# A change to a kernel

A Trainium2 kernel in raw Bass. Each change is traced through the code before it is run; then its result is given, and at the end why.

## The inputs

From the reference program:

~~~python
kernel_name = 'mk_adaln_d2_jaxref_r8_2b1cf7'
~~~

The reference program's inputs, by name, type and shape:

~~~text
L0_attn_query: float32 [4, 1024, 128]
L0_attn_Wq: float32 [128, 128]
L0_attn_bq: float32 [128]
L0_attn_Wk: float32 [128, 128]
L0_attn_bk: float32 [128]
L0_attn_Wv: float32 [128, 128]
L0_attn_bv: float32 [128]
L0_attn_Wo: float32 [128, 128]
L0_attn_bo: float32 [128]
L0_ffn_Wr: float32 [128, 8]
L0_ffn_br: float32 [8]
L0_ffn_W1: float32 [8, 128, 512]
L0_ffn_b1: float32 [8, 512]
L0_ffn_W2: float32 [8, 512, 128]
L0_ffn_b2: float32 [8, 128]
L0_c: float32 [4, 128]
L0_wmod: float32 [128, 768]
L1_attn_Wd_q_w: float32 [128, 64]
L1_attn_Wd_q_b: float32 [64]
L1_attn_Wu_q_w: float32 [64, 128]
L1_attn_Wu_q_b: float32 [128]
L1_attn_Wq_r_w: float32 [64, 128]
L1_attn_Wq_r_b: float32 [128]
L1_attn_Wk_r_w: float32 [128, 128]
L1_attn_Wk_r_b: float32 [128]
L1_attn_Wd_kv_w: float32 [128, 64]
L1_attn_Wd_kv_b: float32 [64]
L1_attn_Wu_k_w: float32 [64, 128]
L1_attn_Wu_k_b: float32 [128]
L1_attn_Wu_v_w: float32 [64, 128]
L1_attn_Wu_v_b: float32 [128]
L1_attn_Wo_w: float32 [128, 128]
L1_attn_Wo_b: float32 [128]
L1_ffn_router_w: float32 [16, 128]
L1_ffn_gate_up_proj: float32 [16, 128, 256]
L1_ffn_down_proj: float32 [16, 128, 128]
L1_ffn_shared_gate_w: float32 [512, 128]
L1_ffn_shared_up_w: float32 [512, 128]
L1_ffn_shared_down_w: float32 [128, 512]
L1_c: float32 [4, 128]
L1_wmod: float32 [128, 768]
~~~

## The kernel

This version passes the check below. Parts that the changes do not touch are left out, as marked.

~~~python
from contextlib import ExitStack
import concourse.bass as bass
import numpy as np
from concourse import mybir
F32, BF16, I32 = mybir.dt.float32, mybir.dt.bfloat16, mybir.dt.int32
ALU = mybir.AluOpType
ACT = mybir.ActivationFunctionType
AX = mybir.AxisListType
P = 128
B, L = 4, 1024
TB = L // P
NT = B * TB
H, HD = 16, 8
# ... lines 14 to 21 left out
SA, CA, GA, SB, CB, GB = range(6)
# ... lines 23 to 30 left out
    def __init__(self, eng, sem, base=0):
        self.eng, self.sem, self.base, self.n = eng, sem, base, 0
# ... lines 33 to 38 left out
class Names:
    turn, halves, lasting = 0, (), ()
# ... lines 41 to 43 left out
        cls.turn, cls.halves, cls.lasting = 0, (free[LASTING:LASTING + HALF], free[LASTING + HALF:]), free[:LASTING]
# ... lines 45 to 57 left out
    def sb(self, name, shape, dt=F32):
        return self.ctx.enter_context(self.nc.sbuf_tensor(self.prefix + name, shape, dt))
    def ps(self, name, shape, dt=F32):
        return self.ctx.enter_context(self.nc.psum_tensor(self.prefix + name, shape, dt))
    def sem(self, name):
        self.sems.append(self.nc.alloc_semaphore(self.prefix + name, next(self.numbers)))
        return self.sems[-1]
def wait_apart(eng, sem, value, least=1):
# ... lines 66 to 77 left out
def bounded_gate_on(eng, link, M, tmp, l, g):
    gv, s, a = M.mod[:, l, :, g * P:(g + 1) * P], tmp[:, 0:B, :], tmp[:, B:2 * B, :]
    link(eng.tensor_scalar(s, gv, 0.0, 2.0, ALU.is_ge, ALU.mult))
    link(eng.tensor_scalar(s, s, -1.0, None, ALU.add))
    link(eng.tensor_tensor(a, s, gv, ALU.mult))
    link(eng.tensor_scalar(a, a, 0.25, None, ALU.max))
    link(eng.tensor_tensor(gv, s, a, ALU.mult))
def variance_and_mean(dve, link, M, tiles, var_ready, sign=1.0):
    st, d, v, mean = M.stats[:, tiles, :], M.ln_d[:, tiles], M.ln_v[:, tiles], M.mean[:, tiles]
    link(dve.tensor_tensor(d, st[:, :, 1], st[:, :, 4], ALU.subtract))
    link(dve.scalar_tensor_tensor(out=v, in0=d, scalar=P / 4.0, in1=d, op0=ALU.mult, op1=ALU.mult))
# ... lines 89 to 93 left out
def turn_order():
# ... lines 95 to 105 stand in the diff
            order += [("xT", b + 2, 0), ("xT", b + 2, 1)]
    return {use: u for u, use in enumerate(order)}
def phase_front(nc, D, M):
    at = turn_order()
    with Names(nc, "fr_") as n:
        ld_c, ld_x, ld_qkv, ld_o, ld_later = n.sem("ld_c"), [n.sem(f"ld_x{b}") for b in range(B)], n.sem("ld_qkv"), n.sem("ld_o"), n.sem("ld_later")
        sig_exp, dve_step, pool_step, sc_ready = n.sem("sig_exp"), n.sem("dve_step"), n.sem("pool_step"), n.sem("sc_ready")
        col_mm, modcol_ready, mod_mm, mod_out, mod_ready = n.sem("col_mm"), n.sem("modcol_ready"), n.sem("mod_mm"), n.sem("mod_out"), n.sem("mod_ready")
        stats_ready, rstd_ready, norm1, norm2_dve, norm2_act = (n.sem("stats_ready"), n.sem("rstd_ready"), n.sem("norm1"),
# ... lines 115 to 124 left out
        psC = [n.ps(f"psC{i}", [P, 512]) for i in range(3)]
        wmod0, cT = n.sb("wmod0", [P, 6 * P]), n.sb("cT", [P, 2, B])
        e, sc, scb0 = n.sb("sig_e", [P, 2, B]), n.sb("silu_c", [P, 2, B]), n.sb("silu_c_bc", [P, B, P])
        tmp = n.sb("tmp", [P, 2 * B, P])
        var_d, nmr = n.sb("var_d", [P, TB]), n.sb("nmr", [P, NT])
        hT, hT2 = n.sb("hT", [P, L]), n.sb("hT2", [P, L])
# ... lines 131 to 138 left out
        ctx, ctxT = n.sb("ctx", [P, TB, P]), n.sb("ctxT", [P, L])
# ... lines 140 to 146 left out
        later = [
            (M.wmod1, D["wmod"][:, 1, :]), (M.wr0, D["wr0"]), (M.br0, D["br0"].partition_broadcast(P)),
            (M.tri, D["tri"]), (M.lane, D["lane"].partition_broadcast(P)), (M.idents, D["idents"].partition_broadcast(P)),
            (M.tiles, D["tiles"].partition_broadcast(P)), (M.pcol, D["pcol"]), (M.ip1, D["ip1"].partition_broadcast(P)),
# ... lines 151 to 162 left out
        with nc.Block() as block:
            @block.sync
            def _(sp):
# ... lines 166 to 185 left out
                sp.wait_ge(ld_later, 16 * (len(later) - EARLY_LOADS))
            @block.gpsimd
            def _(pool):
                link = Link(pool, pool_step)
                def first_rstd(b):
                    pool.wait_ge(var_ready, 1 if b == 0 else 2)
                    pool.tensor_tensor(M.rstd[:, tiles_of(b)], M.ln_v[:, tiles_of(b)], M.half[:, 0:TB], ALU.pow).then_inc(rstd_ready, 1)
                def second_rstd(b):
                    v, mean, r = M.ln_v[:, tiles_of(b)], M.mean[:, tiles_of(b)], M.rstd[:, tiles_of(b)]
                    if b < B - 1:
                        pool.wait_ge(stats_ready, b + 1)
                        st = M.stats[:, tiles_of(b), :]
                        link(pool.tensor_tensor(var_d[:], st[:, :, 1], st[:, :, 4], ALU.subtract))
                        pool.tensor_tensor(mean, st[:, :, 1], st[:, :, 4], ALU.add)
                        link(pool.tensor_tensor(v, var_d[:], var_d[:], ALU.mult))
                        link(pool.tensor_scalar(v, v, P / 4.0, None, ALU.mult))
                        pool.tensor_scalar(mean, mean, 0.5, None, ALU.mult)
                        link(pool.tensor_tensor(v, v, st[:, :, 2], ALU.add))
                        link(pool.tensor_tensor(v, v, st[:, :, 5], ALU.add))
                        link(pool.tensor_scalar(v, v, 1.0 / P, LN_EPS, ALU.mult, ALU.add))
                    else:
                        pool.wait_ge(var_ready, 3)
# ... lines 208 to 218 stand in the diff
                link(pool.tensor_tensor(bog[:], M.bo0[:].unsqueeze(1).to_broadcast([P, B, P]), ga, ALU.mult))
                def add_bias(b):
# ... lines 221 to 231 stand in the diff
                link = Link(dve, dve_step)
                def stats(tiles):
                    for i in tiles:
# ... lines 235 to 249 left out
                def normalise1(b):
                    dve.wait_ge(rstd_ready, b + 1)
                    for t in range(TB):
                        i = b * TB + t
                        ins = dve.tensor_scalar(M.h[:, i, :], M.x[:, i, :], M.mean[:, i:i + 1], M.rstd[:, i:i + 1], ALU.subtract, ALU.mult)
                        if t % 4 == 3:
                            ins.then_inc(norm1, 1)
                def normalise2(b):
                    dve.wait_ge(rstd_ready, B + b + 1)
# ... lines 259 to 269 left out
                def context(b, g):
                    t0, t1 = groups[g]
# ... lines 272 to 297 left out
                def modulate(b):
                    hb = M.h[:, tiles_of(b), :]
                    dve.wait_ge(mod_ready, 1)
                    dve.wait_ge(t_mm, at["hT", b, 1] + 1)
# ... lines 302 to 304 left out
                def add_output(b, j):
# ... lines 306 to 308 left out
                    dve.tensor_tensor(xj, xj, psC[j][:].rearrange("p (t f) -> p t f", t=4), ALU.add).then_inc(x_added, 1)
# ... lines 310 to 324 left out
                dve.tensor_copy(scb0[:], sc[:, 0, :].unsqueeze(2).to_broadcast([P, B, P])).then_inc(sc_ready, 1)
# ... lines 326 to 330 left out
                normalise1(0)
# ... lines 332 to 334 left out
                variance(slice(TB, NT), first_stats(3))
# ... lines 336 to 342 stand in the diff
                        if b == 0:
                            dve.wait_ge(ld_o, 16 * (len(outer) + EARLY_LOADS))
                        summary(b)
                    if ahead:
                        bias_kv(b + 1, 0)
                        bias_kv(b + 1, 1)
                    if now:
                        for g in range(NG):
                            context(b, g)
                    if ahead:
# ... lines 353 to 367 stand in the diff
                        add_output(b, 1)
# ... lines 369 to 376 left out
            def _(act):
# ... lines 378 to 395 left out
                def turn_context(b, j):
                    ps = turned("ctxT", b, j)
                    if b >= 1:
                        act.wait_ge(o_mm, 2 * (b - 1) + j + 1)
                    act.activation(ctxT[:, cols[j]], ps[:], ACT.Copy).then_inc(t_out, 1)
# ... lines 401 to 418 left out
                def normalise2(b):
                    act.wait_ge(rstd_ready, B + b + 1)
# ... lines 421 to 426 left out
                def modulation(u):
                    b, (c0, c1) = mod_parts(u)
                    act.wait_ge(mod_mm, u + 1)
                    act.activation(M.mod[:, 0, b, c0:c1], psC[u % 3][:, 0:c1 - c0], ACT.Copy).then_inc(mod_out, 1)
# ... lines 431 to 437 left out
                for b in range(-1, B + 1):
                    now, ahead = 0 <= b < B, b + 1 < B
# ... lines 440 to 456 stand in the diff
                        turn_hT(b + 2, 0)
                        turn_hT(b + 2, 1)
            @block.tensor
            def _(pe):
# ... lines 461 to 465 left out
                def turn(kind, b, j):
                    ps = bank(kind, b, j)
                    for t in range(4):
                        i = 4 * j + t
                        if kind == "ctxT":
                            if t == 0:
                                pe.wait_ge(ctx_ready, NG * b + (2 if j == 0 else 3))
                            src = ctx[:, i, :]
                        else:
                            if t == 0 and kind == "xT":
                                pe.wait_ge(norm1, 2 * b + j + 1)
                            elif t == 0:
                                pe.wait_ge(norm2_act if j else norm2_dve, b + 1)
                            src = M.h[:, b * TB + i, :]
                        mm = pe.transpose(ps[:, t * P:(t + 1) * P], src, M.ident[:])
                    mm.then_inc(t_mm, 1)
                def logits(b):
                    ps = bank("logits", b, 0)
                    pe.wait_ge(t_out, at["hT", b, 1] + 1)
# ... lines 485 to 487 left out
                def queries(b, j):
                    k = 2 * b + j
                    pe.wait_ge(t_out, at["xT", b, j] + 1)
                    if k >= 1:
                        pe.wait_ge(q_act, k)
                    pe.matmul(psQ[:], M.wq0[:], hT[:, cols[j]], start=True, stop=True).then_inc(q_mm, 1)
# ... lines 494 to 514 left out
                def numerators(b, g):
# ... lines 516 to 523 left out
                    t0, t1 = groups[g]
# ... lines 525 to 527 left out
                def output(b, j):
                    if b == 0 and j == 0:
                        pe.wait_ge(wog_ready, 1)
                    pe.wait_ge(t_out, at["ctxT", b, j] + 1)
# ... lines 532 to 542 left out
                for u in range(2 * B):
                    b, (c0, c1) = mod_parts(u)
                    if u >= 3:
                        pe.wait_ge(mod_out, u - 2)
                    pe.matmul(psC[u % 3][:, 0:c1 - c0], scb0[:, b, :], wmod0[:, c0:c1], start=True, stop=True).then_inc(mod_mm, 1)
# ... lines 548 to 552 left out
                for b in range(-1, B + 1):
                    now, ahead = 0 <= b < B, b + 1 < B
# ... lines 555 to 559 left out
                    if now:
                        for g in range(NG):
                            numerators(b, g)
                    if ahead:
# ... lines 564 to 579 stand in the diff
                        logits(b - 1)
                    if b + 2 < B:
                        turn("xT", b + 2, 0)
                        turn("xT", b + 2, 1)
class Dispatch:
    def __init__(self, n, M, E, NS, psR, psN, psI, ohlo):
        self.M, self.E, self.NS, self.psR, self.psN, self.psI, self.ohlo = M, E, NS, psR, psN, psI, ohlo
# ... lines 587 to 591 left out
        self.t1, self.oh = n.sb("t1", [P, NT, E]), n.sb("oh", [P, NT, E], BF16)
# ... lines 593 to 609 left out
        link(dve.scalar_tensor_tensor(out=self.t1[:], in0=hit[:], scalar=-64.0,
                                      in1=self.per_expert(self.M.idents[:, 0:self.E]), op0=ALU.mult, op1=ALU.add))
        link(dve.tensor_reduce(self.first[:], self.t1[:], AX.X, ALU.min))
    def choose(self, dve, link):
        dve.tensor_tensor(self.oh[:], self.t1[:], self.per_tile(self.first[:]), ALU.is_equal).then_inc(self.oh_ready, 1)
# ... lines 615 to 633 left out
        link(dve.scalar_tensor_tensor(out=self.t1[:], in0=self.per_expert(self.starts[:]), scalar=float(P),
                                      in1=self.psR[:, 0:NT * self.E].rearrange("p (t e) -> p t e", e=self.E),
                                      op0=ALU.mult, op1=ALU.add))
# ... lines 637 to 640 left out
    def tiles(self, dve, link):
        M, NS = self.M, self.NS
        link(dve.tensor_scalar(self.hii[:], M.slot[:], P.bit_length() - 1, None, ALU.arith_shift_right))
        link(dve.tensor_copy(self.hif[:], self.hii[:]))
        link(dve.scalar_tensor_tensor(out=self.lof[:], in0=self.hif[:], scalar=-float(P), in1=self.posf[:],
                                      op0=ALU.mult, op1=ALU.add))
# ... lines 647 to 658 left out
    def owners(self, dve, link):
        NS = self.NS
# ... lines 661 to 665 left out
    def sources(self, dve, link):
        NS = self.NS
        dve.wait_ge(self.inv_mm, 1)
        link(dve.tensor_scalar(self.tile_row[:], self.psI[:, NS:2 * NS], float(P), -float(P), ALU.mult, ALU.add))
        link(dve.scalar_tensor_tensor(out=self.tile_row[:], in0=self.tile_row[:], scalar=0.0, in1=self.psI[:, 0:NS],
                                      op0=ALU.max, op1=ALU.add))
# ... lines 672 to 690 left out
GT = 4
LAG_T, LAG_Y = 3, 4
RING = 4
WINDOW = 3
def phase_ffn0(nc, D, M):
    E, NS = E0, NS0
    with Names(nc, "f0_") as n:
# ... lines 698 to 700 left out
        mod_mm, mod_out = n.sem("mod_mm"), n.sem("mod_out")
        got = [n.sem(f"got{i}") for i in range(NS // GT)]
# ... lines 703 to 715 left out
        tmp = n.sb("tmp", [P, 2 * B, P])
# ... lines 717 to 721 left out
        with nc.Block() as block:
# ... lines 723 to 731 left out
            def _(pool):
# ... lines 733 to 759 stand in the diff
            def _(act):
                def modulated(b):
                    act.wait_ge(mod_mm, b + 1)
                    act.activation(M.mod[:, 1, b, :], mod_ps[b % 2][:, 0:6 * P], ACT.Copy).then_inc(mod_out, 1)
                act.wait_ge(shifted, 1)
                act.activation(disp.t1[:], disp.t1[:], ACT.Exp).then_inc(exp_done, 1)
                for b in range(B):
                    modulated(b)
                for k in range(NS + LAG_T):
                    q = k // GT
                    if k < NS and k % GT == 0:
# ... lines 771 to 773 left out
                        act.activation(xT[q % 2][:].rearrange("p t e -> p (t e)"), psX[q % 2][:], ACT.Copy).then_inc(xT_ready, 1)
# ... lines 775 to 781 left out
            def _(dve):
# ... lines 783 to 785 left out
                dve.tensor_tensor(disp.t1[:], lg[:], disp.per_tile(disp.first[:]), ALU.subtract).then_inc(shifted, 1)
# ... lines 787 to 891 left out
NGRP = B * H // QUAD
KC = L // P
# ... lines 894 to 899 left out
VC = QUAD * (HD + 1)
STORES = (3, 4)
# ... lines 902 to 906 left out
def load_group(sp, M, g, a):
# ... lines 908 to 911 left out
    sp.dma_start(M.V[a][:, :, 0:VC], M.v_rows[g]).then_inc(M.group_in[a], 16)
def declare_heads(M, n):
    M.Q = [n.sb(f"Q{i}", [P, 2, L], BF16) for i in range(NBUF)]
    M.K = [n.sb(f"K{i}", [P, 2, L], BF16) for i in range(NBUF)]
    M.V = [n.sb(f"V{i}", [P, KC, VC + VW], F32) for i in range(NBUF)]
    M.mx = [n.sb(f"mx{i}", [P, QUAD, 4]) for i in range(2)]
    M.mr = n.sb("mr", [P, QUAD * 4])
    M.mp = n.sb("mp", [P, P // (QUAD * 4), QUAD * 4], BF16)
# ... lines 920 to 922 left out
    return 0 if v == 0 else score_at((v - 1) * KC + TURN, QUAD - 1) + 1
# ... lines 924 to 933 stand in the diff
        gathered = [n.sem(f"gathered{i}") for i in range(NM)]
# ... lines 935 to 938 left out
        full_ready, part1, rest1, part2, part3 = ([n.sem(f"{x}{q}") for q in "qk"] for x in ("full_ready", "part1_", "rest1_", "part2_", "part3_"))
        qk_stored, v_stored = M.qk_stored, M.v_stored
        ones, nmr, bvs = n.sb("ones", [MROWS, L], BF16), n.sb("nmr", [P, NT]), n.sb("bvs", [P, P])
        late = [M.attn[:, u, :] for u in range(BORROWED, 2 * NGRP)]
        rope, weighed = M.attn[:, BORROWED:BORROWED + 4, :].rearrange("p (a c) t -> p a (c t)", a=2), \
            M.attn[:, BORROWED + 4:BORROWED + 6, :].rearrange("p c (t e) -> p (c t) e", e=P)
# ... lines 945 to 952 stand in the diff
        psT, psC = psA[1][:, 0:512], psA[1][:, 512:1024]
# ... lines 954 to 965 left out
        def store(eng, b, qk):
            eng.wait_ge(part3[qk], 2 * b + 2)
# ... lines 968 to 974 stand in the diff
                sp.dma_start(rope, D["rope"]).then_inc(ld, 16)
# ... lines 976 to 980 left out
                sp.wait_ge(ld_ones, 16 * 4 * NBUF)
                for b in range(B):
                    if b == 1:
                        for qk in range(2):
                            sp.wait_ge(qk_stored[qk], 16 * STORES[qk])
                        sp.wait_ge(v_stored, 16 * 4)
                        for a in range(NBUF):
# ... lines 988 to 994 stand in the diff
                    a, half = (v // 2) % NBUF, v % 2
# ... lines 996 to 1004 left out
                for v in range(NUNITS):
                    maxima(v)
                    if v == 0:
                        for qk in range(2):
                            sp.wait_ge(M.qk_stored[qk], 16 * STORES[qk] * B)
                        sp.wait_ge(M.v_stored, 16 * 4 * B)
                    g = v // 2 + 2
                    if v % 2 == 0 and NBUF <= g < NGRP:
                        sp.wait_ge(pv_done, 2 * GSTEPS * (g - NBUF + 1))
# ... lines 1014 to 1016 left out
# ... lines 1017 to 1029 stand in the diff
                def half(m):
# ... lines 1031 to 1060 stand in the diff
                    if v >= 1:
# ... lines 1062 to 1066 left out
                    link(pool.tensor_tensor(mr[:], mr[:], mp[:, 0, :], ALU.subtract))
                    link(pool.tensor_tensor(mp[:, 1, :], mr[:], zero, ALU.add))
                    pool.tensor_tensor(mp[:, 2, :], mr[:], mp[:, 1, :], ALU.subtract).then_inc(m_split, 1)
            @block.vector
# ... lines 1071 to 1080 stand in the diff
                    link(ins)
                    xb = M.x[:, t0:t1, :]
                    link(dve.tensor_tensor(xb, xb, weighed[:, t0 % TB:t0 % TB + w, :], ALU.add))
                    for i in range(t0, t1):
                        ins = dve.bn_stats(M.stats[:, i, :], M.x[:, i, :])
                    st, d, v, mean = M.stats[:, t0:t1, :], M.ln_d[:, t0:t1], M.ln_v[:, t0:t1], M.mean[:, t0:t1]
                    link(ins)
                    dve.tensor_tensor(mean, st[:, :, 1], st[:, :, 4], ALU.add)
                    link(dve.tensor_tensor(d, st[:, :, 1], st[:, :, 4], ALU.subtract))
                    dve.tensor_scalar(mean, mean, -0.5, None, ALU.mult)
                    link(dve.scalar_tensor_tensor(out=v, in0=d, scalar=P / 4.0, in1=d, op0=ALU.mult, op1=ALU.mult))
                    link(dve.tensor_tensor(v, v, st[:, :, 2], ALU.add))
                    link(dve.tensor_tensor(v, v, st[:, :, 5], ALU.add))
                    dve.tensor_scalar(v, v, 1.0 / P, LN_EPS, ALU.mult, ALU.add).then_inc(var_ready, 1)
                def rotate(m, qk):
                    u, a, s = psR[qk]
                    bu, j = 1 + 3 * qk, slice((m % 2) * 512, (m % 2) * 512 + 512)
                    dve.wait_ge((u_mm, k_mm)[qk], m + 1)
                    dve.scalar_tensor_tensor(out=ras[qk], in0=a, scalar=M.bcol1[:, bu + 1:bu + 2], in1=rope[:, 0, j],
                                             op0=ALU.add, op1=ALU.mult).then_inc(dve_step, 1)
                    link.n += 1
                    link(dve.scalar_tensor_tensor(out=rbs[qk], in0=s, scalar=M.bcol1[:, bu + 2:bu + 3], in1=rope[:, 1, j],
                                                  op0=ALU.add, op1=ALU.mult))
                def whole(m, qk):
                    u, bu = psR[qk][0], 1 + 3 * qk
                    link(dve.tensor_tensor(ras[qk], ras[qk], rbs[qk], ALU.add))
                    if m >= 1:
                        dve.wait_ge(rest1[qk], m)
# ... lines 1109 to 1115 stand in the diff
                dve.tensor_tensor(M.bo1[:], M.bo1[:], psR[1][0][:, 0:P], ALU.add).then_inc(bv_ready, 1)
                combine(0)
                combine(1)
                dve.wait_ge(ld, 16)
                for m in range(NM):
# ... lines 1121 to 1135 stand in the diff
                    for t in range(2):
# ... lines 1137 to 1140 left out
                        dve.tensor_reduce(mx[v % 2][:, h, qt:qt + 1], psA[t][:], AX.X, ALU.max).then_inc(a_max, 1)
# ... lines 1142 to 1148 stand in the diff
                        i = 4 * m + t
                        ins = act.activation(xn[m % 2][:, t, :], M.x[:, i, :], ACT.Identity, bias=nmr[:, i:i + 1], scale=M.rstd[:, i:i + 1])
                    ins.then_inc(xn_ready, 1)
                def modulated(m):
# ... lines 1153 to 1155 left out
                    act.activation(hT[m % 2], psT, ACT.Identity, bias=M.modcol[:, 1, 0, m // 2:m // 2 + 1],
                                   scale=M.modcol[:, 1, 1, m // 2:m // 2 + 1]).then_inc(hT_ready, 1)
                def reduced(m):
                    act.wait_ge(ct_mm, m + 1)
# ... lines 1160 to 1177 stand in the diff
                reduced(0)
                for m in range(NM):
                    if m + 1 < NM:
                        modulated(m + 1)
                    values(m)
# ... lines 1183 to 1191 stand in the diff
                    if v >= 1:
                        act.wait_ge(m_stored, 16 * v)
# ... lines 1194 to 1199 stand in the diff
                    if s >= 2:
# ... lines 1201 to 1212 left out
            def _(pe):
                def turn(m):
                    pe.wait_ge(xn_ready, m + 1)
                    if m >= 1:
                        pe.wait_ge(ct_ready, m)
                    for t in range(4):
                        mm = pe.transpose(psT[:, t * P:(t + 1) * P], xn[m % 2][:, t, :], M.ident[:])
                    mm.then_inc(xn_T, 1)
                def reduce(m):
                    pe.wait_ge(hT_ready, m + 1)
                    pe.matmul(psT, M.wd1[:], hT[m % 2], start=True, stop=True).then_inc(ct_mm, 1)
# ... lines 1224 to 1269 left out
                def turn(v):
                    k = turn_at(v)
                    if k >= 3:
                        pe.wait_ge(s_out, k - 2)
                    pe.wait_ge(m_split, v + 1)
                    pe.transpose(psS[k % 3][:].bitcast(BF16)[:, 0:P], mp[:].rearrange("p c m -> p (c m)"),
                                 M.identb[:]).then_inc(s_mm, 1)
# ... lines 1277 to 1316 left out
def phase_output1(nc, D, M):
    with Names(nc, "o1_") as n:
        num_T, ctx_ready, ctx_T, ctxT_ready = n.sem("num_T"), n.sem("ctx_ready"), n.sem("ctx_T"), n.sem("ctxT_ready")
        o_mm, added, wog_ready, pool_step, dve_step = n.sem("o_mm"), n.sem("added"), n.sem("wog_ready"), n.sem("pool_step"), n.sem("dve_step")
        bog_added, stats_ready, rstd_ready = n.sem("bog_added"), n.sem("stats_ready"), n.sem("rstd_ready")
        var_d = n.sb("var_d", [P, TB])
        psN = [n.ps(f"psN{i}", [P, 1024]) for i in range(2)]
        psC = [n.ps(f"psC{i}", [P, 512]) for i in range(2)]
# ... lines 1325 to 1329 left out
        ctxT = [n.sb(f"ctxT{i}", [P, 2 * P]) for i in range(2)]
        with nc.Block() as block:
            @block.gpsimd
            def _(pool):
                link = Link(pool, pool_step)
                def rstd(b):
                    tiles = slice(b * TB, (b + 1) * TB)
                    st, v, mean, r = M.stats[:, tiles, :], M.ln_v[:, tiles], M.mean[:, tiles], M.rstd[:, tiles]
                    pool.wait_ge(stats_ready, b + 1)
                    link(pool.tensor_tensor(var_d[:], st[:, :, 1], st[:, :, 4], ALU.subtract))
                    pool.tensor_tensor(mean, st[:, :, 1], st[:, :, 4], ALU.add)
                    link(pool.tensor_tensor(v, var_d[:], var_d[:], ALU.mult))
                    link(pool.tensor_scalar(v, v, P / 4.0, None, ALU.mult))
                    pool.tensor_scalar(mean, mean, -0.5, None, ALU.mult)
                    link(pool.tensor_tensor(v, v, st[:, :, 2], ALU.add))
                    link(pool.tensor_tensor(v, v, st[:, :, 5], ALU.add))
                    link(pool.tensor_scalar(v, v, 1.0 / P, LN_EPS, ALU.mult, ALU.add))
                    link(pool.tensor_tensor(r, v, M.half[:, tiles], ALU.pow))
                    pool.tensor_tensor(M.nmr[:, tiles], mean, r, ALU.mult).then_inc(rstd_ready, 1)
# ... lines 1349 to 1436 left out
        self.M, self.banks = M, banks
# ... lines 1438 to 1451 left out
        M, c, f = self.M, k // FCS, k % FCS
# ... lines 1453 to 1497 left out
        M = self.M
# ... lines 1499 to 1506 left out
def phase_ffn1(nc, D, M):
    E, NS, NC = E1, NS1, 2 * B
    with Names(nc, "f1_") as n:
        var_ready, rstd_ready = n.sem("var_ready"), n.sem("rstd_ready")
# ... lines 1511 to 1515 left out
        got = [n.sem(f"got{i}") for i in range(WINDOW + 1)]
# ... lines 1517 to 1520 left out
        gathered = [n.sem(f"gathered{i}") for i in range(WINDOW + 1)]
# ... lines 1522 to 1541 left out
        with nc.Block() as block:
# ... lines 1543 to 1563 left out
            def _(pool):
# ... lines 1565 to 1584 left out
                for i in range(NT):
# ... lines 1586 to 1589 left out
                    pool.indirect_dma_start(
                        out=M.h[:, i, :], out_offset=None, in_=M.result1[:, :],
                        in_offset=bass.IndirectOffsetOnAxis(ap=M.slot[:, i:i + 1], axis=0)).then_inc(gathered[c % len(gathered)], 16)
# ... lines 1593 to 1743 left out
            def _(pe):
                def turn(b):
                    for j in range(2):
                        if b == B - 2:
                            pe.wait_ge(norm_act, 1)
                        elif b == B - 1:
                            pe.wait_ge(norm_dve, j + 1)
                            if j == 1:
                                pe.wait_ge(norm_act, 2)
                        if b >= 1:
                            pe.wait_ge(hT_ready, 2 * (b - 1) + j + 1)
                        for t in range(4):
                            mm = pe.transpose(psT[j][:, t * P:(t + 1) * P], M.h[:, b * TB + 4 * j + t, :], M.ident[:])
                        mm.then_inc(h_T, 1)
# ... lines 1758 to 1837 left out
def program(nc, D, out):
    D["out"] = out
    Names.start(nc)
    with Names(nc) as M:
        declare(nc, M)
        with Names(nc) as rows:
            M.h = rows.sb("h", [P, NT, P])
            with Names(nc) as heads:
                declare_heads(M, heads)
                M.qk_stored, M.v_stored = [M.sem(f"qk_stored{i}") for i in range(2)], M.sem("v_stored")
                M.group_in = [M.sem(f"group_in{i}") for i in range(NBUF)]
                with Names(nc) as layer0:
                    declare_experts0(M, layer0)
                    M.wmod1, M.scb1 = layer0.sb("wmod1", [P, 6 * P]), layer0.sb("scb1", [P, B, P])
# ... lines 1852 to 1855 left out
                    M.attn = attended.sb("attn", [P, NGRP * 2, 512])
# ... lines 1857 to 1862 left out
def declare(nc, M):
    M.x = M.sb("x", [P, NT, P])
    M.stats = M.sb("stats", [P, NT, 6])
    M.ln_d, M.ln_v = M.sb("ln_d", [P, NT]), M.sb("ln_v", [P, NT])
    M.mean, M.rstd, M.half = M.sb("mean", [P, NT]), M.sb("rstd", [P, NT]), M.sb("half", [P, NT])
    M.mod = M.sb("mod", [P, 2, B, 6 * P])
    M.modcol = M.sb("modcol", [P, 2, 4, B])
    M.trib, M.onesb, M.laneb = M.sb("trib", [P, P], BF16), M.sb("onesb", [P, P], BF16), M.sb("laneb", [P, P], BF16)
    M.nmr = M.sb("nmr_l1", [P, NT])
    M.gate, M.zeros = M.sb("gate", [P, NT]), M.sb("zeros", [P, P])
    M.slot, M.expert = M.sb("slot", [P, NT], I32), M.sb("expert", [1, NS1], I32)
    M.result1 = nc.dram_tensor("result1", [NS1 * P, P], F32).ap()
    M.hrows0 = nc.dram_tensor("hrows0", [NT * P, P], F32).ap()
    M.result0 = nc.dram_tensor("result0", [NS0 * P, P], F32).ap()
    M.gidx = M.sb("gidx", [P, NS1], I32)
    M.lane, M.pcol, M.ip1 = M.sb("lane", [P, P]), M.sb("pcol", [P, 1]), M.sb("ip1", [P, NT])
    M.h_stored = M.sem("h_stored")
    M.qk_rows = [nc.dram_tensor(f"{x}_rows", [B * H, KROWS, L], BF16).ap() for x in "qk"]
    M.v_rows = nc.dram_tensor("v_rows", [NGRP, P, KC, VC], F32).ap()
    M.m_rows = nc.dram_tensor("m_rows", [2, MROWS * QUAD * 4, P], BF16).ap()
    M.ident, M.identb = M.sb("ident", [P, P]), M.sb("identb", [P, P], BF16)
    M.wq0, M.wkv0, M.wo0 = M.sb("wq0", [P, P]), M.sb("wkv0", [P, 2 * P]), M.sb("wo0", [P, P])
    M.bq0, M.bkv0, M.bo0 = M.sb("bq0", [P, 1]), M.sb("bkv0", [P, 2 * P]), M.sb("bo0", [P, P])
    M.blockmask, M.headmask = M.sb("blockmask", [P, P]), M.sb("headmask", [P, H])
    M.tri = M.sb("tri", [P, P])
    M.idents, M.tiles = M.sb("idents", [P, E1]), M.sb("tiles", [P, NS1])
    M.wr0, M.br0 = M.sb("wr0", [P, E0]), M.sb("br0", [P, E0])
    M.wd1, M.wuq1, M.wukv1, M.wkr1 = (M.sb("wd1", [P, 2 * DR]), M.sb("wuq1", [P, 3 * P]),
                                      M.sb("wukv1", [P, 2 * P]), M.sb("wkr1", [P, 2 * P]))
    M.bcol1 = M.sb("bcol1", [P, 8])
    M.wo1, M.bo1 = M.sb("wo1", [P, P]), M.sb("bo1", [P, P])
    M.wr1 = M.sb("wr1", [P, E1])
def declare_experts0(M, n):
    M.w10, M.w20 = n.sb("w10", [P, E0, F0]), n.sb("w20", [P, E0, FC0, P])
    M.b10, M.b20 = n.sb("b10", [P, E0, F0]), n.sb("b20", [P, E0, P])
def declare_experts1(M, n):
    M.wgu1, M.wdn1 = n.sb("wgu1", [P, E1, 2 * F1]), n.sb("wdn1", [P, E1, P])
    M.wsg1, M.wsd1 = n.sb("wsg1", [P, 2 * FS]), n.sb("wsd1", [P, FCS, P])
# ... lines 1901 to 1959 left out
~~~

## The check

Each version is built for the chip and then run in the instruction-level simulator with its race detector on. The run must end, and the outputs must be finite and agree with the reference within bounds. A version can fail by a data race, a semaphore race, a deadlock, NaN or inf, wrong values, a read of memory that it has not written, or a refusal by the build. The simulator fills memory that was never written with NaN and refuses most reads of bytes that still belong to an earlier tile.

## Change 1, to the kernel above

~~~diff
--- before.py
+++ after.py
@@ -95,11 +95,9 @@
     order = [("xT", 0, 0), ("xT", 0, 1)]
     for b in range(-1, B + 1):
         if 0 <= b < B:
-            order.append(("ctxT", b, 0))
+            order += [("ctxT", b, 0), ("ctxT", b, 1)]
         if 0 <= b - 1:
             order += [("hT", b - 1, 0), ("hT", b - 1, 1)]
-        if 0 <= b < B:
-            order.append(("ctxT", b, 1))
         if 0 <= b - 1:
             order.append(("logits", b - 1, 0))
         if b + 2 < B:
@@ -208,11 +206,10 @@
                     link(pool.tensor_tensor(r, v, M.half[:, 0:TB], ALU.pow))
                     link(pool.tensor_tensor(nmr[:, tiles_of(b)], mean, r, ALU.mult))
                     pool.tensor_scalar(nmr[:, tiles_of(b)], nmr[:, tiles_of(b)], -1.0, None, ALU.mult).then_inc(rstd_ready, 1)
-                first_rstd(0)
+                for b in range(B):
+                    first_rstd(b)
                 pool.wait_ge(mod_out, 2 * B)
                 bounded_gate_on(pool, link, M, tmp, 0, GA)
-                for b in range(1, B):
-                    first_rstd(b)
                 pool.wait_ge(ld_o, 16 * (len(outer) + EARLY_LOADS))
                 ga = M.mod[:, 0, :, GA * P:(GA + 1) * P]
                 pool.tensor_tensor(wog[:], M.wo0[:].unsqueeze(1).to_broadcast([P, B, P]), ga, ALU.mult).then_inc(wog_ready, 1)
@@ -221,11 +218,13 @@
                     pool.wait_ge(norm1, 2 * b + 2)
                     xb = M.x[:, tiles_of(b), :]
                     pool.tensor_tensor(xb, xb, bog[:, b, :].unsqueeze(1).to_broadcast([P, TB, P]), ALU.add).then_inc(bog_added, 1)
-                for b in range(B):
+                for b in range(B - 1):
                     add_bias(b)
                 cb = M.mod[:, 0, :, CB * P:(CB + 1) * P]
                 pool.tensor_scalar(cb, cb, 1.0, None, ALU.add).then_inc(mod_ready, 1)
-                for b in range(B):
+                second_rstd(0)
+                add_bias(B - 1)
+                for b in range(1, B):
                     second_rstd(b)
             @block.vector
             def _(dve):
@@ -336,7 +335,6 @@
                 dve.tensor_copy(M.scb1[:], sc[:, 1, :].unsqueeze(2).to_broadcast([P, B, P]))
                 dve.tensor_copy(M.sc1[:], sc[:, 1, :])
                 dve.tensor_copy(M.identb[:], M.ident[:])
-                normalise1(1)
                 for b in range(-1, B + 1):
                     now, ahead = 0 <= b < B, b + 1 < B
                     if now:
@@ -353,15 +351,13 @@
                         bias_kv(b + 1, 2)
                         bias_kv(b + 1, 3)
                         positive_k(b + 1, 0)
+                    if b + 2 < B:
+                        normalise1(b + 2)
                     if b >= 1:
                         normalise2(b - 1)
-                    if b == -1:
-                        normalise1(2)
                     if ahead:
                         positive_q(b + 1)
                         positive_k(b + 1, 1)
-                    if b == -1:
-                        normalise1(3)
                     if now:
                         add_output(b, 0)
                         second_stats(b, 0)
@@ -440,17 +436,18 @@
                     if ahead:
                         exponent_k(b + 1, 0)
                         exponent_q(b + 1, 0)
+                    if now:
+                        turn_context(b, 0)
+                    if ahead:
                         exponent_k(b + 1, 1)
                         exponent_q(b + 1, 1)
+                    if now:
+                        turn_context(b, 1)
                     if b >= 1:
                         normalise2(b - 1)
-                    if now:
-                        turn_context(b, 0)
                     if b >= 1:
                         turn_hT2(b - 1, 0)
                         turn_hT2(b - 1, 1)
-                    if now:
-                        turn_context(b, 1)
                     if b >= 1:
                         keep_logits(b - 1)
                     if b + 2 < B:
@@ -564,16 +561,17 @@
                         queries(b + 1, 0)
                         keys(b + 1, 2)
                         keys(b + 1, 3)
-                        queries(b + 1, 1)
                     if now:
                         turn("ctxT", b, 0)
-                    if b >= 1:
-                        turn("hT", b - 1, 0)
-                        turn("hT", b - 1, 1)
+                    if ahead:
+                        queries(b + 1, 1)
                     if now:
                         turn("ctxT", b, 1)
                         output(b, 0)
                         output(b, 1)
+                    if b >= 1:
+                        turn("hT", b - 1, 0)
+                        turn("hT", b - 1, 1)
                     if b >= 1:
                         if b == 1:
                             pe.wait_ge(ld_o, 16 * (len(outer) + EARLY_LOADS))
@@ -733,27 +731,22 @@
                 link = Link(pool, pool_step)
                 pool.wait_ge(M.h_stored, 16 * B)
                 pool.wait_ge(disp.idx_ready, 1)
-                def later_gates(q):
-                    if q == WINDOW + 1:
-                        bounded_gate_on(pool, link, M, tmp, 0, GB)
-                        pool.wait_ge(mod_out, B)
-                    if q == WINDOW + 2:
-                        cb = M.mod[:, 1, :, CB * P:(CB + 1) * P]
-                        link(pool.tensor_scalar(cb, cb, 1.0, None, ALU.add))
-                        bounded_gate_on(pool, link, M, tmp, 1, GA)
-                    if q == WINDOW + 3:
-                        bounded_gate_on(pool, link, M, tmp, 1, GB)
                 for k in range(NS):
                     q = k // GT
                     if k % GT == 0:
-                        if q == 2:
-                            pool.wait_ge(got[1], 16 * GT)
-                        later_gates(q)
+                        if q >= 2 and q % 2 == 0:
+                            pool.wait_ge(got[q - 1], 16 * GT)
                         if q >= WINDOW:
                             pool.wait_ge(x_T, q - WINDOW + 1)
                     pool.indirect_dma_start(
                         out=row_tile(k), out_offset=None, in_=M.hrows0[:, :],
                         in_offset=bass.IndirectOffsetOnAxis(ap=M.gidx[:, k:k + 1], axis=0)).then_inc(got[q], 16)
+                bounded_gate_on(pool, link, M, tmp, 0, GB)
+                pool.wait_ge(mod_out, B)
+                cb = M.mod[:, 1, :, CB * P:(CB + 1) * P]
+                link(pool.tensor_scalar(cb, cb, 1.0, None, ALU.add))
+                bounded_gate_on(pool, link, M, tmp, 1, GA)
+                bounded_gate_on(pool, link, M, tmp, 1, GB)
                 for s in got:
                     pool.wait_ge(s, 16 * GT)
             @block.scalar
@@ -924,10 +917,7 @@
 def head_at(s, j):
     return (1, 3, 0, 2)[j] if s + AHEAD < NSTEPS else (1, 0, 3, 2)[j]
 def phase_project_attention1(nc, D, M):
-    NM = 2 * B
-    pieces = [(0, 4), (4, 8)] + [(b * TB, (b + 1) * TB) for b in range(1, B)]
-    piece_of = [0, 1] + [1 + m // 2 for m in range(2, NM)]
-    AHEAD_TILES, BORROWED = 16, 12
+    NM, BORROWED = 2 * B, 3
     with Names(nc, "p1_") as n:
         ld, ld_ones, ones_set = n.sem("ld_rope"), n.sem("ld_ones"), n.sem("ones_set")
         dve_step, pool_step, var_ready, rstd_ready = n.sem("dve_step"), n.sem("pool_step"), n.sem("var_ready"), n.sem("rstd_ready")
@@ -945,8 +935,12 @@
         xn = [late[6 + i].rearrange("p (t e) -> p t e", e=P) for i in range(2)]
         hT, ctT, ras, rbs = late[8:10], late[10:12], late[12:14], late[14:16]
         full, rest = M.attn[:, BORROWED + 16:BORROWED + 18, :], M.attn[:, BORROWED + 18:BORROWED + 20, :]
-        parts = [n.sb(f"part{i}", [P, 2, L], BF16) for i in range(3)]
-        vout = n.sb("vout", [P, TB, H, HD + 1])
+        parts = [[n.sb(f"part{i}", [P, 2, L], BF16)[:] for i in range(3)],
+                 [M.attn[:, BORROWED + u:BORROWED + u + 2, :].rearrange("p c t -> p (c t)").bitcast(BF16).rearrange("p (k t) -> p k t", k=2)
+                  for u in (20, 22, 24)]]
+        VCOLS = TB * H * (HD + 1)
+        vout = [n.sb("vout", [P, TB, H, HD + 1])[:],
+                M.attn[:, BORROWED + 26:BORROWED + 29, :].rearrange("p c t -> p (c t)")[:, 0:VCOLS].rearrange("p (t h d) -> p t h d", t=TB, h=H)]
         psA = [n.ps(f"psA{i}", [P, L]) for i in range(2)]
         psS = [n.ps(f"psS{i}", [P, 512]) for i in range(3)]
         acc = n.ps("acc", [P, 512])
@@ -968,7 +962,7 @@
             blocks = M.qk_rows[qk][b * H:(b + 1) * H, :, :].rearrange("h (d c) t -> (h d) c t", d=HD)
             for part, c0, step, count in RUNS[qk]:
                 eng.dma_start(blocks[:, c0:c0 + step * (count - 1) + 1:step, :],
-                              parts[part][:, qk, :].unsqueeze(1).to_broadcast([P, count, L])).then_inc(qk_stored[qk], 16)
+                              parts[b % 2][part][:, qk, :].unsqueeze(1).to_broadcast([P, count, L])).then_inc(qk_stored[qk], 16)
         with nc.Block() as block:
             @block.sync
             def _(sp):
@@ -988,7 +982,7 @@
                             load_group(sp, M, a, a)
                     sp.wait_ge(v_out, 2 * b + 2)
                     for q in range(4):
-                        sp.dma_start(M.v_rows[b * 4 + q], vout[:, :, 4 * q:4 * q + 4, :].rearrange("p t h c -> p t (h c)")).then_inc(v_stored, 16)
+                        sp.dma_start(M.v_rows[b * 4 + q], vout[b % 2][:, :, 4 * q:4 * q + 4, :].rearrange("p t h c -> p t (h c)")).then_inc(v_stored, 16)
                     store(sp, b, 0)
                     store(sp, b, 1)
                 def maxima(v):
@@ -1017,13 +1011,15 @@
             @block.gpsimd
             def _(pool):
                 link = Link(pool, pool_step)
-                def gather(t0, t1):
-                    for i in range(t0, t1):
+                def gather(c):
+                    if c >= 1:
+                        pool.wait_ge(gathered[c - 1], 64)
+                    for i in range(4 * c, 4 * c + 4):
                         pool.indirect_dma_start(
                             out=M.h[:, i, :], out_offset=None, in_=M.result0[:, :],
-                            in_offset=bass.IndirectOffsetOnAxis(ap=M.slot[:, i:i + 1], axis=0)).then_inc(gathered[i // 4], 16)
+                            in_offset=bass.IndirectOffsetOnAxis(ap=M.slot[:, i:i + 1], axis=0)).then_inc(gathered[c], 16)
                 def rstd(c):
-                    tiles = slice(*pieces[c])
+                    tiles = slice(4 * c, 4 * c + 4)
                     pool.wait_ge(var_ready, c + 1)
                     link(pool.tensor_tensor(M.rstd[:, tiles], M.ln_v[:, tiles], M.half[:, tiles], ALU.pow))
                     pool.tensor_tensor(nmr[:, tiles], M.mean[:, tiles], M.rstd[:, tiles], ALU.mult).then_inc(rstd_ready, 1)
@@ -1031,30 +1027,26 @@
                     j = slice((m % 2) * 512, (m % 2) * 512 + 512)
                     pool.wait_ge(rest1[0], m + 1)
                     pool.wait_ge(part2[0], m + 1)
-                    pool.tensor_tensor(parts[2][:, 0, j], rest[:, 0, :], parts[1][:, 0, j], ALU.subtract).then_inc(part3[0], 1)
+                    pool.tensor_tensor(parts[m // 2 % 2][2][:, 0, j], rest[:, 0, :], parts[m // 2 % 2][1][:, 0, j], ALU.subtract).then_inc(part3[0], 1)
                     pool.wait_ge(full_ready[1], m + 1)
                     pool.wait_ge(part1[1], m + 1)
                     if m >= 1:
                         pool.wait_ge(part3[1], m)
-                    pool.tensor_tensor(rest[:, 1, :], full[:, 1, :], parts[0][:, 1, j], ALU.subtract).then_inc(rest1[1], 1)
+                    pool.tensor_tensor(rest[:, 1, :], full[:, 1, :], parts[m // 2 % 2][0][:, 1, j], ALU.subtract).then_inc(rest1[1], 1)
                     pool.wait_ge(part2[1], m + 1)
-                    pool.tensor_tensor(parts[2][:, 1, j], rest[:, 1, :], parts[1][:, 1, j], ALU.subtract).then_inc(part3[1], 1)
-                gather(0, 4)
-                pool.wait_ge(gathered[0], 64)
-                gather(4, 8)
+                    pool.tensor_tensor(parts[m // 2 % 2][2][:, 1, j], rest[:, 1, :], parts[m // 2 % 2][1][:, 1, j], ALU.subtract).then_inc(part3[1], 1)
+                gather(0)
+                gather(1)
                 rstd(0)
+                gather(2)
                 rstd(1)
-                pool.wait_ge(gathered[1], 64)
-                gather(8, AHEAD_TILES)
-                rstd(2)
+                gather(3)
                 for m in range(NM):
-                    later = AHEAD_TILES + 4 * m
-                    if later < NT:
-                        pool.wait_ge(gathered[later // 4 - 1], 64)
-                        gather(later, later + 4)
-                    if m % 2 == 1 and m // 2 + 3 < len(pieces):
-                        rstd(m // 2 + 3)
+                    if m + 2 < NM:
+                        rstd(m + 2)
                     half(m)
+                    if m + 4 < NM:
+                        gather(m + 4)
                 link = Link(pool, at_step)
                 for v in range(NUNITS):
                     pool.wait_ge(a_max, 2 * KC * (v + 1))
@@ -1071,10 +1063,9 @@
             def _(dve):
                 link = Link(dve, dve_step)
                 def combine(c):
-                    t0, t1 = pieces[c]
-                    b, w = t0 // TB, t1 - t0
-                    for r in range(t0 // 4, t1 // 4):
-                        dve.wait_ge(gathered[r], 64)
+                    t0, t1, w = 4 * c, 4 * c + 4, 4
+                    b = t0 // TB
+                    dve.wait_ge(gathered[c], 64)
                     for i in range(t0, t1):
                         ins = dve.scalar_tensor_tensor(out=weighed[:, i % TB, :], in0=M.h[:, i, :], scalar=M.gate[:, i:i + 1],
                                                        in1=M.mod[:, 0, b, GB * P:(GB + 1) * P], op0=ALU.mult, op1=ALU.mult)
@@ -1109,7 +1100,8 @@
                         dve.wait_ge(part1[qk], m)
                     dve.scalar_tensor_tensor(out=full[:, qk, :], in0=u, scalar=M.bcol1[:, bu:bu + 1], in1=ras[qk],
                                              op0=ALU.add, op1=ALU.add).then_inc(full_ready[qk], 1)
-                dve.memset(vout[:, :, :, HD:HD + 1], 1.0)
+                for v in vout:
+                    dve.memset(v[:, :, :, HD:HD + 1], 1.0)
                 dve.memset(ones[:], 1.0).then_inc(ones_set, 1)
                 dve.tensor_copy(bvs[:], M.bcol1[:, 7:8].to_broadcast([P, P])).then_inc(bv_ready, 1)
                 dve.wait_ge(bias_mm, 1)
@@ -1121,15 +1113,13 @@
                     j = slice((m % 2) * 512, (m % 2) * 512 + 512)
                     rotate(m, 0)
                     whole(m, 0)
-                    if m == 0:
-                        combine(2)
-                    elif m % 2 == 1 and m // 2 + 3 < len(pieces):
-                        combine(m // 2 + 3)
-                    rotate(m, 1)
+                    if m + 2 < NM:
+                        combine(m + 2)
                     dve.wait_ge(part1[0], m + 1)
                     if m >= 1:
                         dve.wait_ge(part3[0], m)
-                    dve.tensor_tensor(rest[:, 0, :], full[:, 0, :], parts[0][:, 0, j], ALU.subtract).then_inc(rest1[0], 1)
+                    dve.tensor_tensor(rest[:, 0, :], full[:, 0, :], parts[m // 2 % 2][0][:, 0, j], ALU.subtract).then_inc(rest1[0], 1)
+                    rotate(m, 1)
                     whole(m, 1)
                 for s in range(NSTEPS):
                     v, w = s // KC, s % KC
@@ -1142,7 +1132,7 @@
             @block.scalar
             def _(act):
                 def normalise(m):
-                    act.wait_ge(rstd_ready, piece_of[m] + 1)
+                    act.wait_ge(rstd_ready, m + 1)
                     if m >= 2:
                         act.wait_ge(xn_T, m - 1)
                     for t in range(4):
@@ -1160,18 +1150,20 @@
                     act.activation(ctT[m % 2], psT, ACT.Identity, bias=M.bcol1[:, 0:1]).then_inc(ct_ready, 1)
                 def values(m):
                     act.wait_ge(v_mm, m + 1)
-                    if m % 2 == 0 and m >= 2:
-                        act.wait_ge(v_stored, 64 * (m // 2))
-                    act.activation(vout[:, 4 * (m % 2):4 * (m % 2) + 4, :, 0:HD], psC.rearrange("p (t h d) -> p t h d", t=4, h=H),
+                    if m % 2 == 0 and m >= 4:
+                        act.wait_ge(v_stored, 64 * (m // 2 - 1))
+                    act.activation(vout[m // 2 % 2][:, 4 * (m % 2):4 * (m % 2) + 4, :, 0:HD], psC.rearrange("p (t h d) -> p t h d", t=4, h=H),
                                    ACT.Copy).then_inc(v_out, 1)
                 def split(m, qk):
                     j = slice((m % 2) * 512, (m % 2) * 512 + 512)
                     act.wait_ge(full_ready[qk], m + 1)
-                    if m % 2 == 0 and m >= 2:
-                        act.wait_ge(qk_stored[qk], 16 * STORES[qk] * (m // 2))
-                    act.activation(parts[0][:, qk, j], full[:, qk, :], ACT.Copy).then_inc(part1[qk], 1)
+                    if m % 2 == 0 and m >= 4:
+                        act.wait_ge(qk_stored[qk], 16 * STORES[qk] * (m // 2 - 1))
+                    act.activation(parts[m // 2 % 2][0][:, qk, j], full[:, qk, :], ACT.Copy).then_inc(part1[qk], 1)
+                def second(m, qk):
+                    j = slice((m % 2) * 512, (m % 2) * 512 + 512)
                     act.wait_ge(rest1[qk], m + 1)
-                    act.activation(parts[1][:, qk, j], rest[:, qk, :], ACT.Copy).then_inc(part2[qk], 1)
+                    act.activation(parts[m // 2 % 2][1][:, qk, j], rest[:, qk, :], ACT.Copy).then_inc(part2[qk], 1)
                 normalise(0)
                 modulated(0)
                 normalise(1)
@@ -1183,9 +1175,11 @@
                     if m + 1 < NM:
                         reduced(m + 1)
                     split(m, 0)
+                    second(m, 0)
                     if m + 2 < NM:
                         normalise(m + 2)
                     split(m, 1)
+                    second(m, 1)
                 def turned(v):
                     k = turn_at(v)
                     act.wait_ge(s_mm, k + 1)
@@ -1194,6 +1188,10 @@
                     act.activation(mT[:], psS[k % 3][:].bitcast(BF16)[0:MROWS * QUAD * 4, 0:P], ACT.Copy).then_inc(s_out, 1)
                 def evacuate(u):
                     act.wait_ge(pv_done, 2 * KC * (u + 1))
+                    if u == BORROWED:
+                        for qk in range(2):
+                            act.wait_ge(qk_stored[qk], 16 * STORES[qk] * B)
+                        act.wait_ge(v_stored, 64 * B)
                     act.activation(M.attn[:, u, :], acc[:], ACT.Copy).then_inc(acc_out, 1)
                 turned(0)
                 for s in range(NSTEPS):
~~~

### Trace

1. Hunks in order.
- `turn_order`: places `("ctxT", b, 1)` before the `hT` uses.
- Front, Pool: all `first_rstd` calls come before the gates. `second_rstd(0)` moves before `add_bias(B - 1)`.
- Front, DVE: `normalise1(b + 2)` is inside the loop.
- Front, ACT and PE: contexts are turned before `hT`, `queries(b + 1, 1)` falls between the two ctxT turns, and the outputs come before `hT`.
- ffn0, Pool: waits on `got[q - 1]` for each even q. The gates follow all gathers.
- p1: `BORROWED` is 3. `parts` and `vout` get two copies, the second in `M.attn`. Gathers, rstd and combine go by 4 tiles, `split` loses its second half to `second`, the waits on `qk_stored` and `v_stored` lag one batch more, and `evacuate(3)` gains waits.

2. Do the three orders of turns agree? For b = 1 the table gives ctxT(1,0), ctxT(1,1), hT(0,0), hT(0,1), logits(0), xT(3,·). PE issues ctxT 0, queries, ctxT 1, outputs, hT 0 and 1, logits, xT. ACT does `turn_context(1,0)`, `turn_context(1,1)`, `turn_hT2(0,0)`, `turn_hT2(0,1)`, `keep_logits(0)`, `turn_hT(3,·)`. All three match, so a bank counted through `at` keeps its owner.

3. Can the front deadlock? ACT reaches `exponent_q(b+1,1)` after `turn_context(b,0)`, and PE issues `queries(b+1,1)` after turning ctxT(b,0). PE waits `q_act`, which by its name comes from the first query half; the body is left out. `output(b,·)` needs ctxT(b,1), now ahead of `normalise2`. hT(b-1) needs `norm2_dve` and `norm2_act`, whose rstd comes from the previous iteration's stats. No cycle appears in the printed lines.

4. Pool against DVE. `rstd_ready` reaches 4 from the first calls, with `var_ready` at 1 and then 2, both set before the DVE loop. `normalise1(1)` runs at b=-1, (2) at b=0, (3) at b=1. `add_bias(2)` needs `norm1` 6, available at b=0 before `add_output(0,·)`. `second_rstd(0)` needs `stats_ready` 1, from the end of b=0, and brings `rstd_ready` to 5, which `normalise2(0)` asks as `B + b + 1`. `add_bias(3)` needs `norm1` 8, given at b=1 before `normalise2(0)`. `add_output(3,·)` comes much later. `modulate(0)` waits on the hT(0,1) turn, which PE issues after the outputs of b=1. DVE has `add_output(1,0)` and `add_output(1,1)` ahead of whatever the left-out tail holds, so this count holds.

5. ffn0. q=2 waits `got[1]` and q=4 waits `got[3]`, each a semaphore of its own with 4 DMAs, so 64 is exact. The gathers still have the wait `x_T >= q - WINDOW + 1`. The gates use only `tmp` and `M.mod`; `mod_out >= B` comes from ACT, which does `modulated` before its tile loop. No printed ffn0 line waits on a gate.

6. p1 geometry. `NGRP * 2` is 32 units of 512 fp32. With base 3: rope 3-6, weighed 7-8, xn 9-10, hT 11-12, ctT 13-14, ras 15-16, rbs 17-18, full 19-20, rest 21-22, parts 23-28, vout 29-31. Each second part has 1024 fp32 = 2048 bf16 = 2 x 1024. `VCOLS` = 8·16·9 = 1152, which fits in 1536. Nothing overlaps and the end is 32. The memset loop writes the ones column of both vout copies before `ones_set`.

7. p1 progress. Pool rstd(2) waits for combine(2), which DVE does after `whole(0,0)` with gathered[2] already issued. ACT `second(0,0)` needs `rest1[0]`, written after that combine. `normalise(2)` needs `rstd_ready` 3, sent before `half(0)`. DVE's `rest1[0]` write waits `part1[0]` from `split`, which does not wait for `second` of that m. At m=2, combine(4) needs gather(4), issued after half(0). At m=5, combine(7) needs gather(7), after half(3). No cycle.

8. Is the reuse of a parts copy guarded? Batch b uses copy b % 2. `split(4, qk)` waits `16 * STORES[qk] * 1`; for q this is 48. SP at b == 1 waits for the same 48 before it issues any store of batch 1, so the 48 can come only from batch 0. This reuse is sound.

9. `split(6, qk)` waits `16 * STORES[qk] * 2`: 96 for q, 128 for k. Who can have incremented by then? Batch 1's stores go out after `part3` 4. Batch 2's stores go out after `part3 >= 6`, which needs m = 0..5 only, all before ACT reaches split(6). Between them SP has only `v_out >= 6` and `part3`; the `if b == 1` waits do not recur, and `store` has no wait on completion. The wait in split(4) covered batch 0 alone. So stores of batches 1 and 2 may be in flight together on one semaphore. With 48 from batch 0, the other 48 may be any mix of 48 from batch 1 and 48 from batch 2.

10. Does the queue order settle that? The Trainium skill (DMA: Bandwidth & Descriptors) says that completion is not FIFO per issuing engine and that two in-flight DMAs sharing a semaphore can fill each other's count. The value 96 therefore does not prove that batch 1 has been read out, and split(6) overwrites copy 1 of `parts`. The earlier wait, `16 * STORES[qk] * (m // 2)`, drained every previous batch before part1 of the next, so two batches were never in flight.

11. `values(6)` has the same shape: it waits `v_stored` 128, while batch 2's four stores may be issued once `v_out` is 6. Batch 0 gives 64; the remaining 64 can mix batches 1 and 2. It comes earlier in ACT order than split(6), since `values(m)` precedes the splits.

12. `evacuate(3)` writes unit 3, the old rope. It waits for the totals of both `qk_stored` and `v_stored`, which no other increment can exceed. Those totals imply all `part3`, hence the last `whole` and every rope read. Units 23-31 are read by the DMAs that are counted. This closes.

13. Weighing. Front order, ffn0, layout and progress hold on the printed lines. What remains is the doubled buffer with one semaphore per stream: at m = 6 ACT waits for 128 on `v_stored`, then 96 and 128 on the qk semaphores, while a later batch's increments are unordered with those waits. The forecast is a semaphore race met first at `values(6)`, with the data race on `vout[1]` and `parts[1]` behind it. The doubt is whether the detector counts stores from one queue as ordered.

Verdict before the run: it fails with a semaphore race (chance of passing: 35 in 100).

### Result

The version failed with a semaphore race.

~~~text
SemaphoreRace: Activation (I-6851) waits for semaphore $103 v_stored >= 128, which can be met by SP (I-4411) (incremented it to 80), SP (I-4412) (incremented it to 96), SP (I-4413) (incremented it to 112), SP (I-4414) (incremented it to 128) and also by SP (I-4425) (incremented it to 144), SP (I-4426) (incremented it to 160), SP (I-4427) (incremented it to 176), SP (I-4428) (incremented it to 192): on hardware the wait may pass after either.
~~~

## Why change 1 failed

Another version passed the same check. Against the failing version (the hunks that bear on the fault; 2 others are left out):

~~~diff
--- before.py
+++ after.py
@@ -962,7 +962,7 @@
             blocks = M.qk_rows[qk][b * H:(b + 1) * H, :, :].rearrange("h (d c) t -> (h d) c t", d=HD)
             for part, c0, step, count in RUNS[qk]:
                 eng.dma_start(blocks[:, c0:c0 + step * (count - 1) + 1:step, :],
-                              parts[b % 2][part][:, qk, :].unsqueeze(1).to_broadcast([P, count, L])).then_inc(qk_stored[qk], 16)
+                              parts[b % 2][part][:, qk, :].unsqueeze(1).to_broadcast([P, count, L])).then_inc(qk_stored[qk][b % 2], 16)
         with nc.Block() as block:
             @block.sync
             def _(sp):
@@ -976,13 +976,13 @@
                 for b in range(B):
                     if b == 1:
                         for qk in range(2):
-                            sp.wait_ge(qk_stored[qk], 16 * STORES[qk])
-                        sp.wait_ge(v_stored, 16 * 4)
+                            sp.wait_ge(qk_stored[qk][0], 16 * STORES[qk])
+                        sp.wait_ge(v_stored[0], 16 * 4)
                         for a in range(NBUF):
                             load_group(sp, M, a, a)
                     sp.wait_ge(v_out, 2 * b + 2)
                     for q in range(4):
-                        sp.dma_start(M.v_rows[b * 4 + q], vout[b % 2][:, :, 4 * q:4 * q + 4, :].rearrange("p t h c -> p t (h c)")).then_inc(v_stored, 16)
+                        sp.dma_start(M.v_rows[b * 4 + q], vout[b % 2][:, :, 4 * q:4 * q + 4, :].rearrange("p t h c -> p t (h c)")).then_inc(v_stored[b % 2], 16)
                     store(sp, b, 0)
                     store(sp, b, 1)
                 def maxima(v):
@@ -1151,14 +1152,14 @@
                 def values(m):
                     act.wait_ge(v_mm, m + 1)
                     if m % 2 == 0 and m >= 4:
-                        act.wait_ge(v_stored, 64 * (m // 2 - 1))
+                        act.wait_ge(v_stored[m // 2 % 2], 64 * (m // 4))
                     act.activation(vout[m // 2 % 2][:, 4 * (m % 2):4 * (m % 2) + 4, :, 0:HD], psC.rearrange("p (t h d) -> p t h d", t=4, h=H),
                                    ACT.Copy).then_inc(v_out, 1)
                 def split(m, qk):
                     j = slice((m % 2) * 512, (m % 2) * 512 + 512)
                     act.wait_ge(full_ready[qk], m + 1)
                     if m % 2 == 0 and m >= 4:
-                        act.wait_ge(qk_stored[qk], 16 * STORES[qk] * (m // 2 - 1))
+                        act.wait_ge(qk_stored[qk][m // 2 % 2], 16 * STORES[qk] * (m // 4))
                     act.activation(parts[m // 2 % 2][0][:, qk, j], full[:, qk, :], ACT.Copy).then_inc(part1[qk], 1)
                 def second(m, qk):
                     j = slice((m % 2) * 512, (m % 2) * 512 + 512)
@@ -1842,7 +1844,8 @@
             M.h = rows.sb("h", [P, NT, P])
             with Names(nc) as heads:
                 declare_heads(M, heads)
-                M.qk_stored, M.v_stored = [M.sem(f"qk_stored{i}") for i in range(2)], M.sem("v_stored")
+                M.qk_stored = [[M.sem(f"{x}_stored{i}") for i in range(2)] for x in "qk"]
+                M.v_stored = [M.sem(f"v_stored{i}") for i in range(2)]
                 M.group_in = [M.sem(f"group_in{i}") for i in range(NBUF)]
                 with Names(nc) as layer0:
                     declare_experts0(M, layer0)
~~~

Change 1 doubled `vout` but kept one `v_stored`. At m = 6 ACT waits `64 * (m // 2 - 1)` = 128, meant as batches 0 and 1. ACT has already run `values(5)`, so `v_out` can be 6. That is all `sp.wait_ge(v_out, 2 * b + 2)` asks for batch 2, and SP's other waits there, on `part3`, only order the writing of `parts`. No wait makes SP see batch 1's stores land first. So I-4411 to I-4414 (80 to 128, batch 1) and I-4425 to I-4428 (144 to 192, batch 2) can be in flight together and both can feed the wait.

The rule is in the message. The Trainium skill (DMA: Bandwidth & Descriptors) supports it for the chip: completion is not FIFO per issuing engine, and two in-flight DMAs on one semaphore fill each other's count. A chip can be harmed: `values(6)` may overwrite `vout[1]` while batch 1 is still being read out (not run).

In the passing kernel `64 * (m // 2)` required every issued batch to have landed before the single buffer was rewritten.

The repair is a cure. `v_stored[b % 2]` with `64 * (m // 4)` asks for 64 on copy 1. Its next source, batch 3, needs `v_out` 8, which comes after `values(6)`.

The trace in hindsight. The forecast was right. Step 11 decided it: the wait for 128, with batch 2 released at `v_out` 6, is the pair in the message, and steps 9 and 10 supply the reasoning. Step 9 overstates one point, "all before ACT reaches split(6)". For q it holds: `second(5, 1)` waits for `rest1[1]` 6, which Pool's `half(5)` sends after the sixth `part3[0]`. For k the sixth `part3[1]` follows `second(5, 1)`, and nothing printed orders it before ACT's `split(6, ·)`. It may come before, which is enough for that race. The 48, 96 and 128 for the qk semaphores recount correctly. The doubt in step 13, whether stores from one queue count as ordered, is settled: their increments do not. The second fault, the same sharing on `qk_stored`, is gone from the passing version, which has one semaphore per copy. Steps 3 and 4 leaned partly on left-out bodies.

To carry over. When a buffer filled by compute and drained by DMA is doubled and its reuse wait lags a batch further, check whether the next batch's DMAs can already be in flight on the same semaphore. If they can, the count no longer names the batch, and one of these has to hold: each copy has its own semaphore, or the next batch's DMAs are issued after a wait that orders them behind the counted ones, or the reuse wait asks for the total of all the batches that can be in flight.
